# A change to a kernel

A Trainium2 kernel in Tile. Each change is traced through the code before it is run; then its result is given, and at the end why.

## The inputs

The reference program's inputs, by name, type and shape:

~~~text
L0_attn_x: float32 [4, 1024, 128]
L0_attn_W_in: float32 [128, 512]
L0_attn_conv_w: float32 [256, 4]
L0_attn_conv_b: float32 [256]
L0_attn_W_xproj: float32 [256, 40]
L0_attn_W_dt: float32 [8, 256]
L0_attn_b_dt: float32 [256]
L0_attn_A_log: float32 [256, 16]
L0_attn_D: float32 [256]
L0_attn_W_out: float32 [256, 128]
L0_ffn_wg: float32 [128, 8]
L0_ffn_w1: float32 [8, 128, 512]
L0_ffn_b1: float32 [8, 512]
L0_ffn_w2: float32 [8, 512, 128]
L0_ffn_b2: float32 [8, 128]
L1_attn_Wq: float32 [128, 128]
L1_attn_Wk: float32 [128, 128]
L1_attn_Wv: float32 [128, 128]
L1_attn_Wo: float32 [128, 128]
L1_attn_Wf1: float32 [128, 8]
L1_attn_Wf2: float32 [8, 128]
L1_attn_Wg1: float32 [128, 8]
L1_attn_Wg2: float32 [8, 128]
L1_attn_norm_weight: float32 [128]
L1_ffn_phi_w: float32 [2048, 128]
L1_ffn_phi_b: float32 [2048]
L1_ffn_expert_w: float32 [64, 128, 128]
L1_ffn_expert_b: float32 [64, 128]
~~~

## The kernel

This version passes the check below. Parts that the changes do not touch are left out, as marked.

~~~python
from contextlib import ExitStack
import concourse.bass as bass
import concourse.tile as tile
from concourse import mybir
from concourse._compat import with_exitstack
from concourse.masks import make_identity, make_upper_triangular
F32 = mybir.dt.float32
I32 = mybir.dt.int32
BF16 = mybir.dt.bfloat16
AF = mybir.ActivationFunctionType
ALU = mybir.AluOpType
AX = mybir.AxisListType
PSUM = bass.MemoryType.PSUM
DRAM = bass.MemoryType.DRAM
P = 128
B, S, D = 4, 1024, 128
T = B * S
NT = T // P
EPS = 1e-5
E, K, H, CAP = 8, 2, 512, 1024
NHC = H // P
NSLOT = E * CAP
NSB = NSLOT // P
DI, DS, DC, DR = 256, 16, 4, 8
NC = DI // P
XO = (0, 32, 64)
POOL_STATES = frozenset(n for n in range(DS) if n * 6 % DS >= 6)
NE, PS = 64, 32
NS = NE * PS
NSC = NS // P
NH, HD = 16, 8
GO = 32
ENGINES = {
# ... lines 34 to 36 left out
COLS = {}
# ... lines 38 to 48 left out
NCOLS = _n
@with_exitstack
def macaron_kernel(ctx: ExitStack, tc: tile.TileContext, a: dict, out: bass.AP):
    nc = tc.nc
    const = ctx.enter_context(tc.tile_pool(name="const", bufs=1))
    small = ctx.enter_context(tc.tile_pool(name="small", bufs=2))
    dram = ctx.enter_context(tc.tile_pool(name="dram", bufs=1, space=DRAM))
    x = const.tile([P, NT, D], F32, name="x")
# ... lines 57 to 59 left out
    def load(name, shape, pool=const, eng=nc.scalar):
        t = pool.tile(shape, F32, name=name, tag=name)
        eng.dma_start(out=t, in_=a[name])
        return t
    cols = load("cols", [P, NCOLS])
    wg = load("wg", [D, E])
    ident = const.tile([P, P], F32, name="ident")
    make_identity(nc, ident)
    eps_t = const.tile([P, 1], F32, name="eps_t")
    nc.gpsimd.memset(eps_t, EPS)
    half_t = const.tile([P, 1], F32, name="half_t")
    nc.gpsimd.memset(half_t, -0.5)
    y2_d = dram.tile([K * T + NSLOT, D], F32, name="y2_d")
    zero = const.tile([P, 512], F32, name="zero")
# ... lines 74 to 80 left out
    def ln_begin(tag):
        return (
            const.tile([P, NT, 2], F32, name=f"mv{tag}"),
            const.tile([P, NT], F32, name=f"rstd{tag}"),
            const.tile([P, NT], F32, name=f"nmr{tag}"),
        )
    def ln_sums(ln, j0, n=4):
        for j in range(j0, j0 + n):
            st = small.tile([P, 6], F32, name="st", bufs=4)
            nc.vector.bn_stats(st, x[:, j, :])
            nc.vector.bn_aggr(ln[0][:, j, :], st)
    def ln_eps(ln, j0, n=4):
        nc.vector.tensor_scalar(
            ln[1][:, j0 : j0 + n], ln[0][:, j0 : j0 + n, 1], EPS, None, ALU.add
        )
    def ln_stats(ln, j0, n=4):
        ln_sums(ln, j0, n)
        ln_eps(ln, j0, n)
    def ln_pow(ln, j0, n=4):
        js = slice(j0, j0 + n)
        nc.gpsimd.tensor_tensor(
            ln[1][:, js], ln[1][:, js], half_t.to_broadcast([P, n]), ALU.pow
        )
    def ln_minus(ln, j0, n=4):
        mv, rstd, nmr = ln
        js = slice(j0, j0 + n)
        nc.vector.scalar_tensor_tensor(
            nmr[:, js], mv[:, js, 0], -1.0, rstd[:, js], ALU.mult, ALU.mult
        )
    def ln_root(ln, j0, n=4):
        ln_pow(ln, j0, n)
        ln_minus(ln, j0, n)
    def ln_group(ln, j0):
        ln_stats(ln, j0)
        ln_root(ln, j0)
    def ln_apply(dst, j, ln):
        _, rstd, nmr = ln
        nc.scalar.activation(
            dst, x[:, j, :], AF.Identity, bias=nmr[:, j : j + 1], scale=rstd[:, j : j + 1]
        )
    def moe_layer(w1, w2, b2, tag, ln, gate):
        xn_d = dram.tile([T, D], F32, name=f"xn_d{tag}")
        with ExitStack() as s:
            rp = s.enter_context(tc.tile_pool(name=f"route{tag}", bufs=1))
            src = rp.tile([P, NSB], I32, name="src")
            dest = rp.tile([P, NSB], I32, name="dest")
            with ExitStack() as s1:
                tp = s1.enter_context(tc.tile_pool(name=f"rtmp{tag}", bufs=1))
                wk = s1.enter_context(tc.tile_pool(name=f"rwork{tag}", bufs=4))
                ps = s1.enter_context(tc.tile_pool(name=f"rps{tag}", bufs=2, space=PSUM))
                ps1 = s1.enter_context(tc.tile_pool(name=f"rps1{tag}", bufs=1, space=PSUM))
                def iota(name, shape, pattern, base=0, mult=0, dtype=F32):
                    t = tp.tile(shape, dtype, name=name)
                    nc.gpsimd.iota(
                        t, pattern, base=base, channel_multiplier=mult,
                        allow_small_or_imprecise_dtypes=True,
                    )
                    return t
                tri_f = tp.tile([P, P], F32, name="tri_f")
                make_upper_triangular(nc, tri_f, val=1.0, diag=False)
                tri = tp.tile([P, P], BF16, name="tri")
                nc.gpsimd.tensor_copy(tri, tri_f)
                colp = ps1.tile([P, P], F32, name="colp")
                ones = tp.tile([P, P], BF16, name="ones")
# ... lines 145 to 150 left out
                keep = tp.tile([P, E, K * NT], F32, name="keep")
                nc.gpsimd.memset(keep, 1.0)
                nc.gpsimd.memset(keep[:, :, 0:1], 0.0)
                mask = tp.tile([P, E, 1 + K * NT], BF16, name="mask")
# ... lines 155 to 158 left out
                m = tp.tile([P, K, NT], F32, name="m")
                t1 = tp.tile([P, NT], F32, name="t1")
                end = tp.tile([P, K, NT], F32, name="end")
                sc = tp.tile([P, NT, E], F32, name="sc")
                eq = tp.tile([P, NT, E], F32, name="eq")
                xn_v = xn_d.rearrange("(j p) d -> p j d", p=P)
                def top_two(lg, js, w):
                    bc = [P, w, E]
                    rev_b = rev.unsqueeze(1).to_broadcast(bc)
# ... lines 168 to 188 left out
                for j in range(0, NT, 4):
                    if j % 8 == 0:
                        lg = ps.tile([P, 8, E], F32, name="lg")
                    xn = wk.tile([P, 4, D], F32, name="xn")
                    pt = ps.tile([P, 4, P], F32, name="pt")
# ... lines 194 to 197 left out
                    xT = wk.tile([P, 4, P], F32, name="xT")
# ... lines 199 to 205 left out
                C = K * NT
                tot = ps1.tile([P, E * C], F32, name="tot")
                nc.tensor.matmul(tot, ones, mask[:, :, 0:C], start=True, stop=True)
                pre = ps1.tile([P, E * C], F32, name="pre")
                nc.tensor.matmul(pre, tri, mask[:, :, 1:], start=True, stop=True)
                pos = tp.tile([P, E * C], F32, name="pos")
# ... lines 212 to 217 left out
                slot = tp.tile([P, C], F32, name="slot")
# ... lines 219 to 222 left out
                full = tp.tile([P, C], F32, name="full")
                nc.vector.tensor_tensor(full, slot, end_f, ALU.is_ge)
                slot_i = tp.tile([P, C], I32, name="slot_i")
# ... lines 226 to 228 left out
                hl_i = tp.tile([P, 2, C], I32, name="hl_i")
                nc.vector.tensor_scalar(hl_i[:, 0, :], slot_i, P - 1, None, ALU.bitwise_and)
                nc.vector.tensor_scalar(hl_i[:, 1, :], slot_i, 7, None, ALU.logical_shift_right)
                hl = tp.tile([P, 2, C], BF16, name="hl")
                nc.vector.tensor_copy(hl, hl_i)
                inv = ps1.tile([P, 2, NSB], F32, name="inv")
                W = 8
                for c0 in range(0, C, W):
                    cs = slice(c0, c0 + W)
                    lo = wk.tile([P, W, P], BF16, name="lo")
# ... lines 239 to 243 left out
                    hi = wk.tile(hb, BF16, name="hi")
# ... lines 245 to 248 left out
                    hv = wk.tile([P, W, 2, NSB], BF16, name="hv")
# ... lines 250 to 258 left out
                none = tp.tile([P, NSB], F32, name="none")
                nc.vector.tensor_scalar(none, inv[:, 1, :], 0.0, None, ALU.is_equal)
                nc.vector.tensor_tensor(none, none, spare, ALU.mult)
                row = tp.tile([P, NSB], F32, name="row")
# ... lines 263 to 268 left out
                d = tp.tile([P, NT], F32, name="d")
                nc.gpsimd.tensor_tensor(d, m[:, 1, :], m[:, 0, :], ALU.subtract)
                nc.scalar.activation(d, d, AF.Exp)
                g1 = tp.tile([P, NT], F32, name="g1")
# ... lines 273 to 278 left out
            with ExitStack() as s1:
                gp = s1.enter_context(tc.tile_pool(name=f"gath{tag}", bufs=20))
                wk = s1.enter_context(tc.tile_pool(name=f"ework{tag}", bufs=3))
                ps = s1.enter_context(tc.tile_pool(name=f"eps{tag}", bufs=2, space=PSUM))
                psh = s1.enter_context(tc.tile_pool(name=f"epsh{tag}", bufs=4, space=PSUM))
                NBLK = NSB // 4
                gs, dTs, hTs, eos = {}, {}, {}, {}
                spacer = wk.tile([P, 1], F32, name="spacer")
                def gather(c):
                    gs[c] = gp.tile([P, D], F32, name="g")
                    nc.gpsimd.indirect_dma_start(
                        out=gs[c], out_offset=None, in_=xn_d,
                        in_offset=bass.IndirectOffsetOnAxis(ap=src[:, c : c + 1], axis=0),
                    )
                def scatter(c):
                    d = nc.gpsimd.indirect_dma_start(
                        out=y2_d,
                        out_offset=bass.IndirectOffsetOnAxis(ap=dest[:, c : c + 1], axis=0),
                        in_=eos[c // 4][:, c % 4, :], in_offset=None,
                    )
                    tc.declare_no_dep(d.ins, group=f"rows{tag}", reason="rows of their own")
                    tc.add_to_no_dep_group(f"rows{tag}", d.ins)
                def turn(blk):
                    pt = ps.tile([P, 4, P], F32, name="pt")
                    for i in range(4):
                        nc.tensor.transpose(pt[:, i, :], gs.pop(blk * 4 + i), ident)
                    dTs[blk] = wk.tile([P, 4 * P], F32, name="dT")
                    nc.vector.tensor_copy(dTs[blk], pt.rearrange("p i q -> p (i q)"))
                def hidden(blk):
                    e = blk * 4 * P // CAP
                    dT = dTs.pop(blk)
                    hT = hTs[blk] = wk.tile([P, NHC, 4 * P], F32, name="hT")
                    for hc in range(NHC):
                        ph = psh.tile([P, 4 * P], F32, name="ph")
# ... lines 313 to 319 left out
                def output(blk):
                    e = blk * 4 * P // CAP
                    hT = hTs.pop(blk)
                    po = ps.tile([P, 4, D], F32, name="po")
# ... lines 324 to 329 left out
                    eos[blk] = wk.tile([P, 4, D], F32, name="eo", bufs=4)
# ... lines 331 to 333 left out
                AHEAD = 4
# ... lines 335 to 355 left out
    def combine(yp, gate, ln, n=2):
        y_v = y2_d[: K * T, :].rearrange("(k j p) d -> p k j d", k=K, p=P)
        ys = {}
        def bring(j):
            if j < NT:
                y = ys[j] = yp.tile([P, K, 4, D], F32, name="y")
                for k in range(K):
                    nc.sync.dma_start(out=y[:, k, :, :], in_=y_v[:, k, j : j + 4, :])
        def second(j, i):
            nc.vector.scalar_tensor_tensor(
                ys[j][:, 1, i, :], ys[j][:, 1, i, :], gate[:, 1, j + i : j + i + 1],
                x[:, j + i, :], ALU.mult, ALU.add,
            )
        def pieces(j):
            y = ys[j]
            for i in range(4):
                nc.scalar.activation(
                    y[:, 0, i, :], y[:, 0, i, :], AF.Copy,
                    scale=gate[:, 0, j + i : j + i + 1],
                )
            second(j, 0)
            second(j, 1)
            yield
            second(j, 2)
            second(j, 3)
            yield
            nc.vector.tensor_tensor(
                x[:, j : j + 4, :], y[:, 0, :, :], y[:, 1, :, :], ALU.add
            )
            yield
            ln_sums(ln, j, 2)
            yield
            ln_sums(ln, j + 2, 2)
            ln_eps(ln, j)
            yield
            ln_pow(ln, j)
            yield
            del ys[j]
            bring(j + 4 * n)
            yield
            ln_minus(ln, j)
            yield
        return bring, pieces
    def run(pieces):
        for _ in pieces:
            pass
    def mamba_layer(ln, ln_next, first):
        HB = 512
        NJ = HB // P
        bc_d = dram.tile([B, 2, 2, DS, HB], F32, name="bc_d")
        with ExitStack() as s:
            wp = s.enter_context(tc.tile_pool(name="mw", bufs=1))
            xp = s.enter_context(tc.tile_pool(name="mx", bufs=2))
            bp = s.enter_context(tc.tile_pool(name="mb", bufs=2))
            tp = s.enter_context(tc.tile_pool(name="mtmp", bufs=2))
            wk = s.enter_context(tc.tile_pool(name="mwork", bufs=4))
            ps = s.enter_context(tc.tile_pool(name="mps", bufs=1, space=PSUM))
            psb = s.enter_context(tc.tile_pool(name="mpsb", bufs=1, space=PSUM))
            psa = s.enter_context(tc.tile_pool(name="mpsa", bufs=4, space=PSUM))
            psy = s.enter_context(tc.tile_pool(name="mpsy", bufs=1, space=PSUM))
# ... lines 416 to 419 left out
            cw = wp.tile([P, DC, DI], F32, name="cw")
# ... lines 421 to 425 left out
            def col(name, c):
                i = COLS[name].start + c
                return cols[:, i : i + 1]
            A = wp.tile([P, NC * DS], F32, name="A")
            nc.scalar.activation(A, cols[:, COLS["A_log"]], AF.Exp)
            nc.vector.tensor_scalar(A, A, -1.0, None, ALU.mult)
            dg = wp.tile([P, NC, P], F32, name="dg")
            for c in range(NC):
                nc.vector.tensor_scalar(dg[:, c, :], ident, col("D", c), None, ALU.mult)
            xTs = [wp.tile([P, DC - 1 + S], F32, name=f"xT{i}") for i in range(2)]
            for t in xTs:
                nc.gpsimd.memset(t[:, 0 : DC - 1], 0.0)
            def prologue(b, h, r, ps=ps, tag="mm"):
# ... lines 439 to 442 left out
                for i in range(NJ):
                    g = b * (S // P) + h * NJ + i
                    xn = wk.tile([P, D], F32, name="xn")
# ... lines 446 to 449 left out
                pt = ps.tile([P, NJ, P], F32, name="pt", tag=tag)
# ... lines 451 to 455 left out
                zs = bp.tile([P, NC, HB], F32, name="zs", bufs=3)
                uc = bp.tile([P, NC, HB], F32, name="uc")
                pu = None
                for q in range(2 * NC + 1):
# ... lines 460 to 467 left out
                    if q < 2 * NC:
                        pu = ps.tile([P, HB], F32, name="pu", tag=tag)
# ... lines 470 to 485 left out
                dbc = r["dbc"] = bp.tile([XO[2] + DS, HB], F32, name="dbc")
                pp = ps.tile([P, HB], F32, name="pp", tag=tag)
# ... lines 488 to 499 left out
                delta = bp.tile([P, HB, NC], F32, name="delta")
                du = bp.tile([P, HB, NC], F32, name="du")
                e = tp.tile([P, HB, NC], F32, name="e")
                pd = None
                for c in range(NC + 1):
# ... lines 505 to 511 left out
                    if c < NC:
                        pd = ps.tile([P, HB], F32, name="pd", tag=tag)
# ... lines 514 to 519 left out
                w = tp.tile([P, HB, NC], F32, name="w")
                nc.scalar.activation(w, e, AF.Identity, bias=one_t)
                yield
                l = tp.tile([P, HB, NC], F32, name="l")
# ... lines 524 to 534 left out
            one_t = wp.tile([P, 1], F32, name="one_t")
            nc.gpsimd.memset(one_t, 1.0)
            NG = 4
            carry = {}
            def fetch(r, n):
                b, h = r["b"], r["h"]
                if n % NG == 0:
                    r["C", n // NG] = wk.tile([P, NG, HB], F32, name="Cs", bufs=3)
# ... lines 543 to 546 left out
                if n in POOL_STATES:
                    r["B", n] = wk.tile([P, HB], F32, name="Bs")
# ... lines 549 to 551 left out
                else:
                    r["B", n] = psb.tile([P, HB], F32, name="pb")
# ... lines 554 to 559 left out
            def feed(r, n):
                eng = nc.gpsimd if n in POOL_STATES else nc.vector
                dBu = r["dBu", n] = wk.tile([P, HB, NC], F32, name="dBu")
                eng.tensor_tensor(
                    dBu, r["du"], r.pop(("B", n)).unsqueeze(2).to_broadcast([P, HB, NC]),
                    ALU.mult,
                )
            def decay(r, n):
                for c in range(NC):
                    dA = r["dA", n, c] = psa.tile([P, HB], F32, name="dA")
                    nc.scalar.activation(
                        dA, r["delta"][:, :, c], AF.Exp,
                        scale=A[:, c * DS + n : c * DS + n + 1],
                    )
            def scan(r, n):
                b, h = r["b"], r["h"]
                dBu = r.pop(("dBu", n))
                hst = r["h", n] = wk.tile([P, HB, NC], F32, name="hst")
                for c in range(NC):
                    nc.vector.tensor_tensor_scan(
                        hst[:, :, c], r.pop(("dA", n, c)), dBu[:, :, c],
                        0.0 if h == 0 else carry[b][:, c, n : n + 1],
                        ALU.mult, ALU.add,
                    )
            def keep(r, n):
                b = r["b"]
                if r["h"] == 0:
                    if n == 0:
                        carry[b] = xp.tile([P, NC, DS], F32, name="carry")
                    nc.scalar.copy(carry[b][:, :, n], r["h", n][:, HB - 1, :])
            def times_c(r, n):
                hc = r["hc", n] = wk.tile([P, HB, NC], F32, name="hc", bufs=3)
                Cs = r["C", n // NG][:, n % NG, :]
                nc.gpsimd.tensor_tensor(
                    hc, r.pop(("h", n)), Cs.unsqueeze(2).to_broadcast([P, HB, NC]), ALU.mult
                )
            def sums(r, n):
                if n == 0:
                    r["py"] = psy.tile([P, NC, HB], F32, name="py")
# ... lines 599 to 608 left out
            def epilogue(r):
                zs = r["zs"]
                nc.vector.tensor_tensor(zs, zs, r["py"], ALU.mult)
                yield
                yield
                po = ps.tile([P, NJ, D], F32, name="po", tag="mm")
                for i in range(NJ):
                    for c in range(NC):
                        nc.tensor.matmul(
                            po[:, i, :], zs[:, c, i * P : (i + 1) * P], w_out[:, c, :],
                            start=(c == 0), stop=(c == NC - 1),
                        )
                yield
                jj = r["b"] * (S // P) + r["h"] * NJ
                nc.vector.tensor_tensor(
                    x[:, jj : jj + NJ, :], x[:, jj : jj + NJ, :], po, ALU.add
                )
                yield
                ln_stats(ln_next, jj, NJ)
                yield
# ... lines 629 to 631 left out
            def at(f, k):
                if 0 <= k < len(units):
                    f(rs[units[k][0]], units[k][1])
            with tc.manual_schedule(engines=ENGINES):
# ... lines 636 to 650 left out
                LEAD = 5
                ahead, old, behind = (iter(()) for _ in range(3))
                for k in range(-LEAD, len(units) + 7):
# ... lines 654 to 656 left out
                    if k < 0:
                        next(ahead, None)
                        continue
                    if k > DS and k % DS == 2:
                        behind = epilogue(rs[k // DS - 1])
                    next(behind, None)
                    at(fetch, k + 3)
                    at(scan, k)
                    at(keep, k)
# ... lines 666 to 668 left out
                    at(sums, k - 2)
                    next(old, None)
                    next(ahead, None)
    MAX_B = 8.0
    MAX_N2 = 2.0
    def soft_weights(pool):
        phiN = load("phiT", [D, NS], pool)
        pbc = pool.tile([P, NSC], F32, name="pbc")
        flag = pool.tile([1, 1], I32, name="flag")
        with (
            tc.tile_pool(name="fold", bufs=2) as wk,
            tc.tile_pool(name="foldp", bufs=2, space=PSUM) as ps,
        ):
            pb = wk.tile([NSC, P], F32, name="pb", bufs=1)
            nc.scalar.dma_start(out=pb, in_=a["phib"].rearrange("(c p) -> c p", p=P))
            ones = wk.tile([P, P], F32, name="ones", bufs=1)
            nc.gpsimd.memset(ones, 1.0)
            n2 = wk.tile([P, NS // 512], F32, name="n2", bufs=1)
            for q in range(NS // 512):
                qs = slice(q * 512, (q + 1) * 512)
                sq = wk.tile([P, 512], F32, name="sq")
                nc.scalar.activation(sq, phiN[:, qs], AF.Square)
                pn = ps.tile([P, 512], F32, name="pn")
                nc.tensor.matmul(pn, ones, sq, start=True, stop=True)
                nc.vector.tensor_reduce(n2[:, q : q + 1], pn, AX.X, ALU.max)
                pr = ps.tile([P, 512], F32, name="pr")
# ... lines 695 to 699 left out
            pt = ps.tile([P, 512], F32, name="pt", tag="pn")
            nc.tensor.transpose(pt[:, :NSC], pb, ident[:NSC, :NSC])
            nc.scalar.copy(pbc, pt[:, :NSC])
            ab = wk.tile([P, 1], F32, name="ab", bufs=1)
# ... lines 704 to 707 left out
            pc = ps.tile([P, 512], F32, name="pc", tag="pr")
            nc.tensor.matmul(pc[:, 0:1], ones, ab, start=True, stop=True)
            nm = wk.tile([P, 1], F32, name="nm", bufs=1)
# ... lines 711 to 715 left out
            pb_d = dram.tile([1, NS], F32, name="pb_d")
# ... lines 717 to 719 left out
    def expert_weights(pool):
        ew = load("ew", [D, NE, D], pool)
        eb = pool.tile([P, NSC, D], F32, name="eb")
        for g in range(4):
            nc.scalar.dma_start(
                out=eb[g * PS : (g + 1) * PS, :, :].rearrange("p c d -> p (c d)"),
                in_=a["eb"][g].partition_broadcast(PS),
            )
        return ew, eb
    def group_sum(pool):
        smod = pool.tile([P, 4, PS], F32, name="smod")
        sm0 = pool.tile([P, PS], F32, name="sm0")
        nc.vector.tensor_reduce(
            sm0, ident.rearrange("p (g s) -> p s g", s=PS), AX.X, ALU.add
        )
        nc.vector.tensor_copy(smod, sm0.unsqueeze(1).to_broadcast([P, 4, PS]))
        return smod
    def soft_bounded(phiN, phiM, pbc, ew, eb, tag, ln, first=None, after=None, last=False):
        TB = 512
        HS = NS // 2
        NG = HS // PS
        NK = 2 * NT
        NQ = NS // 512
        CS = NSC // 2
        NB = T // TB
        out_v = out.rearrange("b (j p) d -> p (b j) d", p=P)
        with ExitStack() as s:
            sp = s.enter_context(tc.tile_pool(name=f"soft{tag}", bufs=1))
            xnp = s.enter_context(tc.tile_pool(name=f"sxn{tag}", bufs=3))
            ep = s.enter_context(tc.tile_pool(name=f"sep{tag}", bufs=3))
            dp = s.enter_context(tc.tile_pool(name=f"sdp{tag}", bufs=4))
            lp = s.enter_context(tc.tile_pool(name=f"slp{tag}", bufs=14))
            wk = s.enter_context(tc.tile_pool(name=f"swk{tag}", bufs=4))
            psl = s.enter_context(tc.tile_pool(name=f"spl{tag}", bufs=2, space=PSUM))
            psm = s.enter_context(tc.tile_pool(name=f"spm{tag}", bufs=4, space=PSUM))
            xT = sp.tile([P, T], F32, name="xT")
            nc.gpsimd.memset(xT[96:P, :], 1.0)
            yt = sp.tile([P, NSC, D], F32, name="yt")
            nmh = sp.tile([P, NT, 2], F32, name="nmh")
            nm = sp.tile([P, NT], F32, name="nm")
            nm_d = dram.tile([1, T], F32, name=f"nm_d{tag}")
            smod = group_sum(sp)
            xns, pts, ls, exs, sms, dms, px = {}, {}, {}, {}, {}, {}, {}
            def norm(j):
                g, i = divmod(j, 4)
                if i == 0:
                    xns[g] = xnp.tile([P, 4, D], F32, name="xn")
                ln_apply(xns[g][:, i, :], j, ln)
            def turn(g):
                pts[g] = psl.tile([P, HS], F32, name="pt", tag="l")
                for i in range(4):
                    nc.tensor.transpose(
                        pts[g][:, i * P : (i + 1) * P], xns[g][:, i, :], ident
                    )
            def take(g):
                nc.scalar.copy(
                    xT[: D - 1, g * TB : (g + 1) * TB], pts.pop(g)[: D - 1, :TB]
                )
            def logits(k):
                j, hf = divmod(k, 2)
                l = ls[k] = psl.tile([P, HS], F32, name="l", tag="l")
                for q in range(2):
                    o = hf * HS + q * 512
                    nc.tensor.matmul(
                        l[:, q * 512 : (q + 1) * 512], xT[:, j * P : (j + 1) * P],
                        phiN[:, o : o + 512], start=True, stop=True,
                    )
                nc.vector.tensor_reduce(nmh[:, j, hf : hf + 1], l, AX.X, ALU.min)
            def expo(k):
                j, hf = divmod(k, 2)
                exs[k] = ep.tile([P, NG, PS], F32, name="ex", tag="e")
                nc.scalar.activation(
                    exs[k].rearrange("p n s -> p (n s)"), ls.pop(k), AF.Exp,
                    bias=nmh[:, j, hf : hf + 1], scale=-1.0,
                )
            def total(k):
                sm = sms[k] = wk.tile([P, NG], F32, name="sm")
                nc.vector.tensor_reduce(sm, exs[k], AX.X, ALU.add)
                nc.vector.reciprocal(sm, sm)
            def weigh(k):
                dms[k] = dp.tile([P, NG, PS], F32, name="dm", tag="d")
                nc.gpsimd.tensor_tensor(
                    dms[k], exs.pop(k), sms.pop(k).unsqueeze(2).to_broadcast([P, NG, PS]),
                    ALU.mult,
                )
            def spread(k):
                j, hf = divmod(k, 2)
                dmf = dms.pop(k).rearrange("p n s -> p (n s)")
                for q in range(2):
                    if j == 0:
                        px[hf * 2 + q] = psm.tile([P, 512], F32, name="px", tag="m")
                    nc.tensor.matmul(
                        px[hf * 2 + q], xns[j // 4][:, j % 4, :],
                        dmf[:, q * 512 : (q + 1) * 512],
                        start=(j == 0), stop=(j == NT - 1),
                    )
            def maxima(j0, n):
                js = slice(j0, j0 + n)
                nc.vector.tensor_reduce(nm[:, js], nmh[:, js, :], AX.X, ALU.min)
                pt = psl.tile([P, HS], F32, name="pt", tag="l")
                nc.tensor.transpose(pt[:n, :P], nm[:, js], ident)
                mr = wk.tile([NT, P], F32, name="mr", bufs=2)
                nc.scalar.copy(mr[:n, :], pt[:n, :P])
                ts = slice(j0 * P, (j0 + n) * P)
                nc.sync.dma_start(
                    out=nm_d[:, ts].rearrange("o (j p) -> (o j) p", p=P), in_=mr[:n, :]
                )
                nc.sync.dma_start(out=xT[D - 1 : D, ts], in_=nm_d[:, ts])
            mids = [{} for _ in range(NQ)]
            def mid_a(q):
                r = mids[q]
                xs = ep.tile([P, 4, P], F32, name="xs", tag="e")
# ... lines 832 to 835 left out
                pt = r["pt"] = psm.tile([P, 4, P], F32, name="pt", tag="m")
                for i in range(4):
                    nc.tensor.transpose(pt[:, i, :], xs[:, i, :], ident)
                mv = wk.tile([P, 4, 2], F32, name="smv")
                for i in range(4):
                    st = small.tile([P, 6], F32, name="st", bufs=4)
                    nc.vector.bn_stats(st, pt[:, i, :])
                    nc.vector.bn_aggr(mv[:, i, :], st)
                rs = r["rs"] = wk.tile([P, 4], F32, name="srs")
                nc.vector.tensor_scalar(rs, mv[:, :, 1], EPS, None, ALU.add)
                nc.gpsimd.tensor_tensor(rs, rs, half_t.to_broadcast([P, 4]), ALU.pow)
                nr = r["nr"] = wk.tile([P, 4], F32, name="snr")
                nc.vector.scalar_tensor_tensor(nr, mv[:, :, 0], -1.0, rs, ALU.mult, ALU.mult)
            def mid_b(q):
                r = mids[q]
                th = dp.tile([P, 4, P], F32, name="th", tag="d")
# ... lines 852 to 856 left out
                pt = psm.tile([P, 4, P], F32, name="pt", tag="m")
                for i in range(4):
                    nc.tensor.transpose(pt[:, i, :], th[:, i, :], ident)
                r["xq"] = dp.tile([P, 4 * P], F32, name="xq", tag="d")
                nc.vector.tensor_copy(r["xq"], pt.rearrange("p i q -> p (i q)"))
            def mid_c(q):
                c = q * 4
                pe = psm.tile([P, 4, D], F32, name="pe", tag="m")
# ... lines 865 to 875 left out
            def clogits(u):
                t, c = divmod(u, CS)
                pl = pls[u] = psl.tile([P, 2, TB], F32, name="pl", tag="l")
                for i in range(2):
                    nc.tensor.matmul(
                        pl[:, i, :], phiM[:, (2 * c + i) * P : (2 * c + i + 1) * P],
                        xT[:, t * TB : (t + 1) * TB], start=True, stop=True,
                    )
            def cexpo(u):
                t, c = divmod(u, CS)
                pl = pls.pop(u)
                L = Ls[u] = lp.tile([P, 2, TB], F32, name="L")
# ... lines 888 to 892 left out
                if c == 1:
                    accs[t] = ep.tile([P, 2, TB], F32, name="acc", tag="e")
# ... lines 895 to 897 left out
                if c == CS - 1:
                    acc = accs[t]
                    accs[t] = dp.tile([P, TB], F32, name="acc1", tag="d")
                    nc.gpsimd.tensor_tensor(accs[t], acc[:, 0, :], acc[:, 1, :], ALU.add)
            def denom(t):
                pd = psm.tile([P, TB], F32, name="pd", tag="m")
                nc.tensor.matmul(
                    pd, smod.rearrange("p g s -> p (g s)"), accs.pop(t), start=True, stop=True
                )
                rds[t] = psm.tile([P, TB], F32, name="rd", tag="m")
                nc.vector.reciprocal(rds[t], pd)
            def cweigh(u):
                t = u // CS
                nc.vector.tensor_tensor(
                    Ls[u], Ls[u], rds[t].unsqueeze(1).to_broadcast([P, 2, TB]), ALU.mult
                )
            def mix(u):
                t, c = divmod(u, CS)
                if c == 0:
                    pys[t] = psm.tile([P, TB], F32, name="py", tag="m")
                L = Ls.pop(u)
# ... lines 919 to 923 left out
                if c == CS - 1:
                    yTs[t] = dp.tile([P, TB], F32, name="yT", tag="d")
                    nc.scalar.copy(yTs[t], pys.pop(t))
            def finish(t):
                po = psm.tile([P, 4, P], F32, name="po", tag="m")
                yT = yTs.pop(t)
                for i in range(4):
                    nc.tensor.transpose(po[:, i, :], yT[:, i * P : (i + 1) * P], ident)
                x4 = x[:, t * 4 : t * 4 + 4, :]
                nc.vector.scalar_tensor_tensor(x4, po, 0.5, x4, ALU.mult, ALU.add)
                if after:
                    after(t * 4)
                if last:
                    nc.sync.dma_start(out=out_v[:, t * 4 : t * 4 + 4, :], in_=x4)
            LAG = 3
            SEAM = 3
            WL, XL = 10, 12
            with tc.manual_schedule(engines=ENGINES):
                if first:
                    bring, pieces = first
                    bring(0)
                    bring(4)
                    run(pieces(0))
                for i in range(4):
                    norm(i)
                turn(0)
                take(0)
                others = iter(())
                if first:
                    run(pieces(4))
                    others = (_ for j in range(8, NT, 4) for _ in pieces(j))
                for k in range(NK + CS * NB + XL + 3):
                    next(others, None)
                    if k < NK:
                        logits(k)
# ... lines 959 to 993 left out
    def soft_layer(phiT, ew, eb, tag, ln, after=None, last=False):
        with ExitStack() as s:
            sp = s.enter_context(tc.tile_pool(name=f"soft{tag}", bufs=1))
            xT = sp.tile([P, T], F32, name="xT")
            nc.gpsimd.memset(xT[96:P, :], 1.0)
            yt = sp.tile([P, NSC, D], F32, name="yt")
            mp = sp.tile([P, NT, PS], F32, name="mp")
            smod = group_sum(sp)
            with ExitStack() as s1:
                mid = s1.enter_context(tc.tile_pool(name=f"smid{tag}", bufs=1))
                xs = mid.tile([P, NS], F32, name="xs")
                with ExitStack() as s2:
                    d1 = s2.enter_context(tc.tile_pool(name=f"sd{tag}", bufs=3))
                    xnp = s2.enter_context(tc.tile_pool(name=f"sxn{tag}", bufs=3))
                    psx = s2.enter_context(
                        tc.tile_pool(name=f"spsx{tag}", bufs=1, space=PSUM)
                    )
                    ps = s2.enter_context(
                        tc.tile_pool(name=f"sps{tag}", bufs=2, space=PSUM)
                    )
                    px = psx.tile([P, NS], F32, name="px")
                    HS = NS // 2
                    NG = HS // PS
                    bc = [P, NG, PS]
                    for j0 in range(0, NT, 4):
                        xn = xnp.tile([P, 4, D], F32, name="xn")
                        pt = ps.tile([P, HS], F32, name="pt", tag="l")
# ... lines 1021 to 1029 left out
                        for i in range(4):
                            j = j0 + i
                            mh = d1.tile([P, 2, PS], F32, name="mh")
                            for hf in range(2):
                                l = ps.tile([P, HS], F32, name="l", tag="l")
# ... lines 1035 to 1042 left out
                                mx = d1.tile([P, NG], F32, name="mx")
                                nc.vector.tensor_reduce(mx, l3, AX.X, ALU.max)
                                ex = d1.tile([P, NG, PS], F32, name="ex")
# ... lines 1046 to 1052 left out
                                tr = d1.tile([P, NG, PS // 2], F32, name="tr")
# ... lines 1054 to 1059 left out
                                sm = d1.tile([P, NG], F32, name="sm")
                                nc.vector.tensor_reduce(sm, tr[:, :, :w], AX.X, ALU.add)
                                nc.vector.reciprocal(sm, sm)
                                dm = d1.tile([P, NG, PS], F32, name="dm")
# ... lines 1064 to 1082 left out
                ps = s1.enter_context(tc.tile_pool(name=f"smps{tag}", bufs=2, space=PSUM))
                xt = mid.tile([P, NSC, D], F32, name="xt")
                smv = mid.tile([P, NSC, 2], F32, name="smv")
                for c in range(0, NSC, 4):
                    pt = ps.tile([P, 4, P], F32, name="pt")
# ... lines 1088 to 1092 left out
                    for i in range(4):
                        st = small.tile([P, 6], F32, name="st", bufs=4)
                        nc.vector.bn_stats(st, xt[:, c + i, :])
                        nc.vector.bn_aggr(smv[:, c + i, :], st)
                srs = mid.tile([P, NSC], F32, name="srs")
                nc.scalar.activation(srs, smv[:, :, 1], AF.Sqrt, bias=eps_t)
                nc.vector.reciprocal(srs, srs)
                for c in range(0, NSC, 4):
                    pt = ps.tile([P, 4, P], F32, name="pt")
# ... lines 1102 to 1110 left out
                    xq = mid.tile([P, 4 * P], F32, name="xq", bufs=2)
                    nc.vector.tensor_copy(xq, pt.rearrange("p i q -> p (i q)"))
                    pe = ps.tile([P, 4, D], F32, name="pe")
# ... lines 1114 to 1123 left out
            with ExitStack() as s1:
                lp = s1.enter_context(tc.tile_pool(name=f"sl{tag}", bufs=2))
                wk = s1.enter_context(tc.tile_pool(name=f"swk{tag}", bufs=2))
                psl = s1.enter_context(tc.tile_pool(name=f"spl{tag}", bufs=2, space=PSUM))
                psm = s1.enter_context(tc.tile_pool(name=f"spm{tag}", bufs=2, space=PSUM))
                psy = s1.enter_context(tc.tile_pool(name=f"spy{tag}", bufs=2, space=PSUM))
                TB = 512
                out_v = out.rearrange("b (j p) d -> p (b j) d", p=P)
                def logits(t):
                    ts = slice(t * TB, (t + 1) * TB)
                    mr = wk.tile([P, 4, 4, PS], F32, name="mr")
# ... lines 1135 to 1137 left out
                    pm = psm.tile([P, TB], F32, name="pm", tag="m")
# ... lines 1139 to 1144 left out
                    mb = wk.tile([P, TB], F32, name="mb")
                    nc.scalar.copy(mb, pm)
                    L = lp.tile([P, NSC, TB], F32, name="L")
                    acc = wk.tile([P, 2, TB], F32, name="acc")
                    for c in range(0, NSC, 2):
                        pl = psl.tile([P, 2, TB], F32, name="pl")
# ... lines 1151 to 1165 left out
                def mix(t, L, acc):
                    pd = psm.tile([P, TB], F32, name="pd", tag="m")
# ... lines 1168 to 1172 left out
                    rd = psm.tile([P, TB], F32, name="rd", tag="m")
                    nc.vector.reciprocal(rd, pd)
                    py = psy.tile([P, TB], F32, name="py")
# ... lines 1176 to 1185 left out
                    yT = wk.tile([P, TB], F32, name="yT")
                    nc.scalar.copy(yT, py)
                    po = psy.tile([P, 4, P], F32, name="po", tag="py")
# ... lines 1189 to 1203 left out
    def gla_layer(ln, ln_next):
        with ExitStack() as s:
            wp = s.enter_context(tc.tile_pool(name="gw", bufs=1))
            bp = s.enter_context(tc.tile_pool(name="gb", bufs=2))
            wk = s.enter_context(tc.tile_pool(name="gwork", bufs=2))
            ps = s.enter_context(tc.tile_pool(name="gps", bufs=2, space=PSUM))
            psv = s.enter_context(tc.tile_pool(name="gpsv", bufs=2, space=PSUM))
            pso = s.enter_context(tc.tile_pool(name="gpso", bufs=2, space=PSUM))
# ... lines 1212 to 1215 left out
            blk = wp.tile([P, NH, HD], F32, name="blk")
# ... lines 1217 to 1225 left out
            sel = wp.tile([P, 2, 2, NH], F32, name="sel")
# ... lines 1227 to 1229 left out
            bsrc = wp.tile([P, 2, HD // 2, 2, NH], F32, name="bsrc")
# ... lines 1231 to 1236 left out
            spread_w = wp.tile([P, 2, P], F32, name="spread_w")
            ph = ps.tile([P, 4, P], F32, name="ph", tag="mm")
# ... lines 1239 to 1243 left out
            hsel = wp.tile([P, 32], F32, name="hsel")
# ... lines 1245 to 1248 left out
            hq = wp.tile([P, 4, 4, 32], F32, name="hq")
            nc.gpsimd.memset(hq, 0.0)
            hback = wp.tile([P, 4, P], F32, name="hback")
            ph = ps.tile([P, 4, P], F32, name="ph", tag="mm")
# ... lines 1253 to 1259 left out
            HB = 512
            NJ = HB // P
            NV = 2
            steps = [(p, i) for p in range(2) for i in range(0, HD // 2, NV)]
            halves = [(b, h) for b in range(B) for h in range(2)]
            NU = len(steps)
            rs = [{} for _ in halves]
            sts, qss, pvs = {}, {}, {}
            def prologue(u):
                r = rs[u]
                j0 = u * NJ
                pt = ps.tile([P, NJ, P], F32, name="pt", tag="mm")
                for i in range(NJ):
                    g = j0 + i
                    xn = wk.tile([P, D], F32, name="xn", bufs=4)
                    ln_apply(xn, g, ln)
                    nc.tensor.transpose(pt[:, i, :], xn, ident)
                xT = bp.tile([P, HB], F32, name="xT")
                nc.scalar.copy(xT, pt.rearrange("p i q -> p (i q)"))
                yield
                qkv = r["qkv"] = bp.tile([P, 3, HB], F32, name="qkv")
                for i in range(2):
                    pq = ps.tile([P, HB], F32, name="pq", tag="mm")
# ... lines 1283 to 1285 left out
                pq = ps.tile([P, HB], F32, name="pq", tag="mm")
                nc.tensor.matmul(pq, wqkv[:, 2, :], xT, start=True, stop=True)
                nc.scalar.copy(qkv[:, 2, :], pq)
                p1 = ps.tile([P, HB], F32, name="p1", tag="mm")
                nc.tensor.matmul(p1[: GO + HD, :], wfg1, xT, start=True, stop=True)
                lr = bp.tile([GO + HD, HB], F32, name="lr")
                nc.scalar.copy(lr, p1[: GO + HD, :])
                yield
                fg = r["fg"] = bp.tile([P, 2, HB], F32, name="fg", bufs=3)
                for i, o in enumerate((0, GO)):
                    p2 = ps.tile([P, HB], F32, name="p2", tag="mm")
# ... lines 1297 to 1301 left out
            def spread(k):
                p, i0 = steps[k % NU]
                pvs[k] = psv.tile([P, NV, HB], F32, name="pv")
                for i in range(NV):
                    qd = slice((i0 + i) * 32, (i0 + i + 1) * 32)
                    nc.tensor.matmul(
                        pvs[k][:, i, :], spread_w[qd, p, :], rs[k // NU]["qkv"][qd, 2, :],
                        start=True, stop=True,
                    )
            def times_k(k):
                nc.vector.tensor_tensor(
                    pvs[k], pvs[k],
                    rs[k // NU]["qkv"][:, 1, :].unsqueeze(1).to_broadcast([P, NV, HB]),
                    ALU.mult,
                )
            def scan(k):
                r = rs[k // NU]
                kv = pvs.pop(k)
                st = sts[k] = wk.tile([P, NV, HB], F32, name="st", bufs=NU + 2)
                for i in range(NV):
                    nc.vector.tensor_tensor_scan(
                        st[:, i, :], r["fg"][:, 0, :], kv[:, i, :],
                        0.0 if halves[k // NU][1] == 0 else sts[k - NU][:, i, HB - 1 : HB],
                        ALU.mult, ALU.add,
                    )
            def times_q(k):
                qss[k] = wk.tile([P, NV, HB], F32, name="qs", bufs=3)
                nc.gpsimd.tensor_tensor(
                    qss[k], sts[k],
                    rs[k // NU]["qkv"][:, 0, :].unsqueeze(1).to_broadcast([P, NV, HB]),
                    ALU.mult,
                )
            def sums(k):
                r = rs[k // NU]
                p, i0 = steps[k % NU]
                if k % NU == 0:
                    r["po"] = pso.tile([P, HB], F32, name="po")
                qs = qss.pop(k)
                for i in range(NV):
                    nc.tensor.matmul(
                        r["po"][(i0 + i) * 32 : (i0 + i + 1) * 32, :],
                        sel[:, p, :, :].rearrange("e r h -> e (r h)"), qs[:, i, :],
                        start=(p == 0), stop=(p == 1),
                    )
            def epilogue(u):
                r = rs[u]
                og = wk.tile([P, HB], F32, name="og")
                nc.vector.scalar_tensor_tensor(
                    og, r["po"], HD ** -0.5, r["fg"][:, 1, :], ALU.mult, ALU.mult
                )
                sq = wk.tile([P, HB], F32, name="sq")
                nc.scalar.activation(sq, og, AF.Square)
                pm = ps.tile([P, P], F32, name="pm", tag="mm")
                for i in range(4):
                    nc.tensor.matmul(
                        pm[i * 32 : (i + 1) * 32, :], hsel, sq[:, i * P : (i + 1) * P],
                        start=True, stop=True,
                    )
                rn = wk.tile([P, P], F32, name="rn")
                nc.scalar.activation(rn, pm, AF.Sqrt, bias=eps_t, scale=1.0 / HD)
                yield
                nc.vector.reciprocal(rn, rn)
                pr = ps.tile([P, HB], F32, name="pr", tag="mm")
                for i in range(4):
                    nc.tensor.matmul(
                        pr[:, i * P : (i + 1) * P], hback[:, i, :], rn, start=True, stop=True
                    )
                yield
                nc.vector.scalar_tensor_tensor(og, og, nw, pr, ALU.mult, ALU.mult)
                py = ps.tile([P, NJ, D], F32, name="py", tag="mm")
                for i in range(NJ):
                    nc.tensor.matmul(
                        py[:, i, :], og[:, i * P : (i + 1) * P], wo, start=True, stop=True
                    )
                yield
                nc.vector.tensor_tensor(
                    x[:, u * NJ : (u + 1) * NJ, :], x[:, u * NJ : (u + 1) * NJ, :], py, ALU.add
                )
                ln_stats(ln_next, u * NJ)
                yield
            NK = NU * len(halves)
# ... lines 1383 to 1404 left out
    def moe(tag, ln, gate):
        with ExitStack() as s:
            wpool = s.enter_context(tc.tile_pool(name=f"moew{tag}", bufs=1))
            w1 = load("w1", [D, E, H], wpool, nc.sync)
            w2 = load("w2", [P, E, NHC, D], wpool, nc.sync)
            b2 = wpool.tile([P, E, D], F32, name="b2")
            nc.sync.dma_start(
                out=b2.rearrange("p e d -> p (e d)"), in_=a["b2"].partition_broadcast(P)
            )
            moe_layer(w1, w2, b2, tag, ln, gate)
    lns = [ln_begin(i) for i in range(6)]
    gates = [const.tile([P, K, NT], F32, name=f"gate{i}") for i in range(2)]
# ... lines 1417 to 1419 left out
    spool = ctx.enter_context(tc.tile_pool(name="softw", bufs=1, side="right"))
    phiN, pbc, flag = soft_weights(spool)
    with tc.tile_pool(name="ya", bufs=4) as yp:
        mamba_layer(lns[1], lns[2], combine(yp, gates[0], lns[1], 4))
    spool2 = ctx.enter_context(tc.tile_pool(name="softw2", bufs=1, side="right"))
    ew, eb = expert_weights(spool2)
    phiM = spool2.tile([D, NS], F32, name="phiM")
    nc.scalar.copy(phiM, phiN)
    mone = spool2.tile([1, 512], F32, name="mone")
    nc.vector.memset(mone, -1.0)
    nc.sync.dma_start(
        out=phiM[D - 1 : D, :].rearrange("o (r c) -> o r c", c=512),
        in_=mone.unsqueeze(1).to_broadcast([1, NS // 512, 512]),
    )
    for j in range(0, NT, 16):
        ln_root(lns[2], j, 16)
    moe("b", lns[2], gates[1])
    def behind_soft(soft):
        gla_layer(lns[4], lns[5])
        for j in range(0, NT, 16):
            ln_root(lns[5], j, 16)
        soft("b", lns[5], last=True)
    def after(j):
        ln_group(lns[4], j)
    bounded = nc.values_load(flag, min_val=0, max_val=1)
    with tc.If(bounded > 0) as cmp:
        def soft(*a_, **k_):
            soft_bounded(phiN, phiM, pbc, ew, eb, *a_, **k_)
        with tc.tile_pool(name="yb", bufs=2) as yp:
            soft("a", lns[3], combine(yp, gates[1], lns[3]), after)
        behind_soft(soft)
    with cmp.Else():
        def soft(*a_, **k_):
            soft_layer(phiN, ew, eb, *a_, **k_)
        nc.scalar.activation(phiN, phiN, AF.Copy, scale=-1.0)
        with tc.tile_pool(name="yc", bufs=2) as yp:
            bring, pieces = combine(yp, gates[1], lns[3])
            bring(0)
            bring(4)
# ... lines 1459 to 1462 left out
def kernel(**inputs):
# ... lines 1464 to 1468 left out
    def per_partition(v):
        v = v.reshape((-1, P) + v.shape[1:])
        return np.moveaxis(v, 1, 0).reshape(P, -1)
    def vh(v, axis=0):
        v = np.moveaxis(v, axis, 0)
        v = v.reshape((NH, HD) + v.shape[1:]).swapaxes(0, 1).reshape(v.shape)
        return np.moveaxis(v, 0, axis)
# ... lines 1476 to 1515 left out
    args = {
        n[3:]: nc.dram_tensor(
# ... lines 1518 to 1521 left out
    out = nc.dram_tensor("out", (B, S, D), F32, kind="ExternalOutput").ap()
# ... lines 1523 to 1527 left out
~~~

## The check

Each version is built for the chip and then run in the instruction-level simulator with its race detector on. The run must end, and the outputs must be finite and agree with the reference within bounds. A version can fail by a data race, a semaphore race, a deadlock, NaN or inf, wrong values, a read of memory that it has not written, or a refusal by the build. The simulator fills memory that was never written with NaN and refuses most reads of bytes that still belong to an earlier tile. Tile gives a tile its slot at its first write; tiles of one tag take their slots in the order in which the code first writes them, while other ready work may be reordered; a deadlock over slots is found when the kernel is built.

## Change 1, to the kernel above

~~~diff
--- before.py
+++ after.py
@@ -113,6 +113,41 @@
     def ln_group(ln, j0):
         ln_stats(ln, j0)
         ln_root(ln, j0)
+    def ln_stats_act(ln, j0, n=4):
+        mv, rstd, nmr = ln
+        js = slice(j0, j0 + n)
+        junk = small.tile([P, D], F32, name="junk")
+        for j in range(j0, j0 + n):
+            nc.scalar.activation(junk, x[:, j, :], AF.Copy, accum_out=mv[:, j, 0:1])
+        nc.scalar.activation(nmr[:, js], mv[:, js, 0], AF.Copy, scale=-1.0 / D)
+        for j in range(j0, j0 + n):
+            nc.scalar.activation(
+                junk, x[:, j, :], AF.Square, bias=nmr[:, j : j + 1], accum_out=mv[:, j, 1:2]
+            )
+        nc.scalar.activation(
+            rstd[:, js], mv[:, js, 1], AF.Identity, bias=eps_t, scale=1.0 / D
+        )
+    def ln_root_pool(ln, j0, n=4):
+        _, rstd, nmr = ln
+        js = slice(j0, j0 + n)
+        nc.gpsimd.tensor_tensor(
+            rstd[:, js], rstd[:, js], half_t.to_broadcast([P, n]), ALU.pow
+        )
+        nc.gpsimd.tensor_tensor(nmr[:, js], nmr[:, js], rstd[:, js], ALU.mult)
+    def ln_pieces(ln, j):
+        yield
+        ln_sums(ln, j, 2)
+        yield
+        ln_sums(ln, j + 2, 2)
+        ln_eps(ln, j)
+        yield
+        ln_pow(ln, j)
+        yield
+        yield
+        ln_minus(ln, j)
+        yield
+        yield
+        yield
     def ln_apply(dst, j, ln):
         _, rstd, nmr = ln
         nc.scalar.activation(
@@ -624,7 +659,7 @@
                     x[:, jj : jj + NJ, :], x[:, jj : jj + NJ, :], po, ALU.add
                 )
                 yield
-                ln_stats(ln_next, jj, NJ)
+                ln_stats_act(ln_next, jj, NJ)
                 yield
             halves = [(b, h) for b in range(B) for h in range(2)]
             rs = [{} for _ in halves]
@@ -659,9 +694,9 @@
                         continue
                     if k > DS and k % DS == 2:
                         behind = epilogue(rs[k // DS - 1])
-                    next(behind, None)
                     at(fetch, k + 3)
                     at(scan, k)
+                    next(behind, None)
                     at(keep, k)
                     at(decay, k + 2)
                     at(times_c, k - 1)
@@ -734,7 +769,7 @@
         )
         nc.vector.tensor_copy(smod, sm0.unsqueeze(1).to_broadcast([P, 4, PS]))
         return smod
-    def soft_bounded(phiN, phiM, pbc, ew, eb, tag, ln, first=None, after=None, last=False):
+    def soft_bounded(phiN, phiM, pbc, ew, eb, tag, ln, first=None, rest=None, after=None, last=False):
         TB = 512
         HS = NS // 2
         NG = HS // PS
@@ -948,10 +983,11 @@
                     norm(i)
                 turn(0)
                 take(0)
-                others = iter(())
                 if first:
                     run(pieces(4))
-                    others = (_ for j in range(8, NT, 4) for _ in pieces(j))
+                else:
+                    pieces = rest
+                others = (_ for j in range(8, NT, 4) for _ in pieces(j))
                 for k in range(NK + CS * NB + XL + 3):
                     next(others, None)
                     if k < NK:
@@ -1377,7 +1413,8 @@
                 nc.vector.tensor_tensor(
                     x[:, u * NJ : (u + 1) * NJ, :], x[:, u * NJ : (u + 1) * NJ, :], py, ALU.add
                 )
-                ln_stats(ln_next, u * NJ)
+                if u < 2:
+                    ln_stats(ln_next, u * NJ)
                 yield
             NK = NU * len(halves)
             with tc.manual_schedule(engines=ENGINES):
@@ -1432,13 +1469,12 @@
         in_=mone.unsqueeze(1).to_broadcast([1, NS // 512, 512]),
     )
     for j in range(0, NT, 16):
-        ln_root(lns[2], j, 16)
+        ln_root_pool(lns[2], j, 16)
     moe("b", lns[2], gates[1])
     def behind_soft(soft):
         gla_layer(lns[4], lns[5])
-        for j in range(0, NT, 16):
-            ln_root(lns[5], j, 16)
-        soft("b", lns[5], last=True)
+        ln_root(lns[5], 0, 8)
+        soft("b", lns[5], rest=lambda j: ln_pieces(lns[5], j), last=True)
     def after(j):
         ln_group(lns[4], j)
     bounded = nc.values_load(flag, min_val=0, max_val=1)
@@ -1450,6 +1486,10 @@
         behind_soft(soft)
     with cmp.Else():
         def soft(*a_, **k_):
+            rest = k_.pop("rest", None)
+            if rest:
+                for j in range(8, NT, 4):
+                    run(rest(j))
             soft_layer(phiN, ew, eb, *a_, **k_)
         nc.scalar.activation(phiN, phiN, AF.Copy, scale=-1.0)
         with tc.tile_pool(name="yc", bufs=2) as yp:
~~~

### Trace

1. The hunks, in order.
- Hunk 1 adds `ln_stats_act` (ScalarE, new SBUF tile `junk` [128,128] F32 in `small`, writes `mv`, `nmr`, `rstd`), `ln_root_pool` (GpSimd, `rstd`, `nmr`) and the generator `ln_pieces`.
- Hunk 2: the mamba epilogue calls `ln_stats_act(ln_next, jj, NJ)` on `lns[2]`.
- Hunk 3: `next(behind, None)` moves behind `fetch` and `scan`; touches PSUM tag "mm", `py`, `zs`, `x`.
- Hunk 4: `soft_bounded` gains `rest`, placed before `after`.
- Hunk 5: `others` is always built, from `rest` when `first` is None.
- Hunk 6: the gla epilogue makes statistics of `lns[5]` only for u < 2.
- Hunk 7: `ln_root_pool` for `lns[2]`; `ln_root(lns[5], 0, 8)`; `rest` is passed.
- Hunk 8: the Else branch runs `rest(j)` for j = 8..28 before `soft_layer`.

2. Positional arguments. The call is `soft("a", lns[3], combine(yp, gates[1], lns[3]), after)`, and `soft` forwards with `soft_bounded(phiN, phiM, pbc, ew, eb, *a_, **k_)`. The four positionals bind as tag="a", ln=lns[3], first=combine(...), and then the next parameter. Before the change that parameter was `after`. The new signature reads `first=None, rest=None, after=None`. Does the diff alter the call? The context line of hunk 8 and hunk 7 show no edit of `soft("a", ...)` in the If branch. The function `after` therefore binds to `rest`, and the parameter `after` is None.

3. What follows inside layer "a". `first` is set, so `pieces` comes from `first` and `pieces = rest` is not run; `rest` is never called and no Python error arises. In `finish(t)`, `if after: after(t * 4)` is false for t = 0, 3 and 7 alike. `ln_group(lns[4], j)` is never traced in the If branch for j = 0, 4, ..., 28.

4. Who else writes `lns[4]`? `ln_begin` only declares `mv4`, `rstd4`, `nmr4` in `const`. `combine` in the If branch writes `lns[3]`. `gla_layer(lns[4], lns[5])` writes `ln_next`, which is `lns[5]`. The only printed writer of `lns[4]` is `after`. The Else branch presumably still passes it to `soft_layer` in lines 1459 to 1462, which are left out; the two branches never both execute. Lines 1417 to 1419 and 1383 to 1404 are left out too.

5. The first read. Gla `prologue(0)` runs `ln_apply(xn, g, ln)` with g = 0: `bias=nmr[:, 0:1]`, `scale=rstd[:, 0:1]` of `lns[4]`. In the If branch these bytes have had no write. Tile gives a slot at the first write, and the only traced write lies later in program text, in Else. The Trainium skill does not say what the builder does with a tile read before its first traced write. At run time ScalarE reads either bytes never written or bytes of an earlier tile; if the read were let through, the NaN fill would pass through `xn`, `xT`, `qkv` into `x`.

6. Which branch runs? `bounded = nc.values_load(flag, ...)`; the lines of `soft_weights` that write `flag` are left out. If Else runs, the fault of step 5 is traced but not executed. The diff tunes `soft_bounded`, which points to it as the usual path, though no printed line proves it.

7. `ln_stats_act`, values. First loop: `mv[:, j, 0]` gets the row sum. `nmr = -sum/128`, the negative mean. Second loop: Square of (x + nmr), accumulated into `mv[:, j, 1]`, is 128·var. `rstd = mv1/128 + eps`. `ln_root_pool` gives `rstd ** -0.5`, then `nmr * rstd` = -mean·rstd, which equals what `ln_minus` formed. `ln_minus` is no longer called on `lns[2]`, so the sum in `mv[:, j, 0]` is not mistaken for a mean. Coverage: jj = b·8 + h·4 gives 0, 4, ..., 28 with NJ = 4; the roots cover 0..15 and 16..31. The values agree.

8. `ln_stats_act`, operands and order. All operands are F32 in SBUF; the accumulator outputs are [128,1] slices. The Trainium skill, page "ScalarE: Activation LUTs", lists scale, bias and an accumulator output for an ACTIVATE. The Copy calls carry only an immediate scale; the pointer biases go with Square and Identity. `junk` is written eight times per call by one engine and never read; two slots rotate over eight calls, and each release depends only on its own writes. The same-engine reads of `mv` and `nmr` are declared operands, so Tile orders them. GpSimd touches `rstd`, `nmr`, `half_t` only, all SBUF.

9. The moved `next(behind)`. At k = 18 the epilogue of unit 0 starts: `zs *= py` now follows `scan(18)` on VectorE. Does `py` (bufs=1) get its next first write earlier? `at(sums, k - 2)` at k = 18 is unit 16, n = 0, and it stands after `next(behind)` still. `scan(18)` needs `decay(18)` from k = 16 and `feed(18)` from an earlier trip, none waiting on `py`. `po` takes tag "mm" at k = 20; `next(ahead)` stays last in the trip, so the order on that tag is unchanged. `fetch` writes `pb` in `psb`, another pool. Last trip: 128 units, k runs to 134; k = 130 starts `epilogue(rs[7])`, whose five pieces run at k = 130..134, with the statistics in the fifth. They are reached.

10. `lns[5]` in layer "b". Gla u = 0, 1 write j = 0..7; `ln_root(lns[5], 0, 8)` covers the same. `ln_pieces` yields nine times against eight in `pieces`. With one `next` per k, group j = 8 takes k = 0..8 with `ln_minus` in its sixth step, k = 5; j = 12 has it at k = 14; j = 28 at k = 45 + 5 = 50. In `combine`, `ln_minus` came in the eighth step: k = 7, 15, ..., 47. So group 28 is three trips later, group 24 at 41 against 39, group 20 at 32 against 31. `logits(56)` first needs j = 28, so `norm(28)` lies some trips before 56; its place is in lines 959 to 993, left out, as are any further `next(others)` calls. A read of `nmr5` before its write is possible there and cannot be settled.

11. Else branch: `rest` is popped, all groups 8..28 run before `soft_layer`, and `last=True` passes on. For layer "a" `pop` returns None.

12. Weighing. Step 5 is certain on every schedule once the If branch runs: gla's first `ln_apply` reads `rstd4` and `nmr4` with no writer. It comes before the possible late read of step 10. A build refusal or a NaN report are the other forms it could take, and a run through Else would avoid it. The forecast is a read of memory never written.

Verdict before the run: it reads memory that it has not written, or goes out of bounds (chance of passing: 6 in 100).

### Result

The version read memory that it had not written, or went out of bounds.

~~~text
RuntimeError: Attempt to read data for sbuf tensor nmr4_103 (id: 27) accessed memory that's uninitialized
~~~

## Trying a fix

Steps 2 to 5 found this fault: `nmr4_103` in the message is the `nmr4` of `lns[4]`. The repair here lets the fourth positional argument bind to `after` again. Moving `rest` behind `after` in the signature does so for every caller, and `rest` is passed only by name.

~~~diff
--- before.py
+++ after.py
@@ -770,5 +770,5 @@
         nc.vector.tensor_copy(smod, sm0.unsqueeze(1).to_broadcast([P, 4, PS]))
         return smod
-    def soft_bounded(phiN, phiM, pbc, ew, eb, tag, ln, first=None, rest=None, after=None, last=False):
+    def soft_bounded(phiN, phiM, pbc, ew, eb, tag, ln, first=None, after=None, rest=None, last=False):
         TB = 512
         HS = NS // 2
~~~

`finish` calls `after(t * 4)` again, so `lns[4]` is written for all 32 columns before `gla_layer` reads it. The patch adds no tile. Layer "b" is the hidden risk: `ln_pieces` yields eight times, not nine, so with one `next` per trip `ln_minus` falls at k = 5, 13, ..., 45, before the 7, ..., 47 of `combine`. A late read is therefore unlikely; the left-out schedule and the accumulator statistics leave some doubt. Chance of passing: 88 in 100.

The patched version passed the check.

The run confirms that the fault on `lns[4]` is gone; the patched version was not run on a chip. The patch cures it: `ln_group` is issued again, and no hunk of the change is given up. The call for layer "a" could name `after=after` as well, which would guard it against a later reordering. The run tested the hunks together, so it proves none of them alone, the moved `next(behind, None)` included.

## Why change 1 failed

The deciding rule is Python's: positional arguments bind in the order of the signature, also through `*a_`. Before the change `after` directly followed `first`, and this order alone protected the call; `after` is the only printed writer of `lns[4]`.

A chip would be harmed too (not run): by the code, the layer norm in front of `gla_layer` would take stale SBUF bytes as scale and bias, and the result is added into `x`.

The trace in hindsight. Step 2 decided it, and steps 3 to 5 carried it to the read of `lns[4]`. Step 10 is false in one count and in what follows from it: `ln_pieces` yields eight times, the same as `pieces`. With one `next` per k, its `ln_minus` for groups 20, 24 and 28 runs at k = 29, 37 and 45, against 31, 39 and 47 in `combine`, so no group is later than its counterpart in `combine`. Steps 4, 6 and 10 rested on left-out lines. The message settles that the build accepted the kernel. The patch changes only the signature of `soft_bounded`, whose one printed call stands in the If branch, so its pass shows that this branch ran. The patched version keeps `ln_pieces`, and the late read of `nmr5` feared in step 10 did not show in the simulator.

To carry over. When a change inserts a parameter in the middle of a helper's signature, rebind every call by position, including calls forwarded through `*a_`, and check that each callback that writes a tile still runs before that tile's first read.
